# A change to a kernel

A Trainium2 kernel in Tile for eight cores. Each change is traced through the code before it is run; then its result is given, and at the end why.

## The inputs

From the reference program:

~~~python
kernel_name = 'mk_conv_preact_d1_conv_nhwc256_90a124'
_drawn_inputs = setup_float32
def setup_float32(seed: int = 0):
    np.random.seed(seed)
    _w = jnp.asarray
    def _rec_inputs():
        import jax
        import jax.numpy as jnp
        _gk = jax.random.key(0)
        x = -0.0003929 + 0.9999 * jax.random.normal(jax.random.fold_in(_gk, 1), (16, 64, 64, 256), jnp.float32)
        return x
    x = _rec_inputs()
    def _L0_conv_setup():
        import jax, jax.numpy as jnp
        import numpy as np
        B, H, W, C = (16, 64, 64, 256)
        key = jax.random.key(0)
        k1, k2, k3 = jax.random.split(key, 3)
        x = jax.random.normal(k1, (B, H, W, C), dtype=jnp.float32)
        W_qkv = jax.random.normal(k2, (C, 3 * C), dtype=jnp.float32) / np.sqrt(C)
        W_out = jax.random.normal(k3, (C, C), dtype=jnp.float32) / np.sqrt(C)
        b_out = jnp.zeros((C,), dtype=jnp.float32)
        return {'x': x, 'W_qkv': W_qkv, 'W_out': W_out, 'b_out': b_out}
    _L0_conv_all = _L0_conv_setup()
    _L0_conv_in = {k: v for k, v in _L0_conv_all.items() if k in ('W_qkv', 'W_out', 'b_out', )}
    del _L0_conv_all
    return {
        "x": x,
        "L0_conv_W_qkv": _L0_conv_in["W_qkv"],
        "L0_conv_W_out": _L0_conv_in["W_out"],
        "L0_conv_b_out": _L0_conv_in["b_out"],
    }
def setup_float32(seed=0):
    import zlib
    import numpy as np
    out = dict(_drawn_inputs(seed))
    spreads = {'L0_conv_b_out': (0.0, 0.1)}
    factors = {}
    for name, (base, spread) in spreads.items():
        noise = np.random.default_rng([zlib.crc32(name.encode()), seed]).standard_normal(out[name].shape)
        drawn = base * np.exp(spread * noise) if base else spread * noise
        out[name] = jnp.asarray(drawn.astype(out[name].dtype))
    for name, factor in factors.items():
        out[name] = (out[name] * factor).astype(out[name].dtype)
    return out
def setup_inputs():
    return {k: jnp.asarray(v).astype(jnp.bfloat16) for k, v in setup_float32(0).items()}
~~~

## The kernel

This version passes the check below.

~~~python
import re
import ml_dtypes
import numpy as np
from concourse import bass, mybir
from concourse.libnrt import PhysicalAddress, logical_to_physical_core_id
from concourse.replica_groups import get_dma_mask_from_physical
GROUPS = [list(range(8))]
WAVES = [4] * 8
LAND = 6
HALVES = 2
PIECES = tuple((i, i + 1) for i in range(7))
DEPTH = 4
BF = mybir.dt.bfloat16
F32 = mybir.dt.float32
ALU = mybir.AluOpType
ACTF = mybir.ActivationFunctionType
WARM = 15
LO, HI = 1e-20, 1e20
def _order():
    o = []
    text = """d0 warm tr00 tr01 x3 wa x3 sa0 s0 g0 tr10 x2 tr11 x3 d1 h100 bprep0 wb x2 w0 h101 b11 k00 sa1 k01 tr20 s1 g1 t00
        t01 send0 y0 d2 bprep1 w1 tr21 k10 bpreq0 b20 k11 b21 c00 c10 c20 ca0 t10 sa2 s2 g2 c30 t11 fh000 cb0 fh010 fh001
        send1 o000 bprep2 fh011 o001 f01 w2 z000 tr30 o010 k20 o011 z001 bpreq1 tr31 c01 c11 k21 h300 h301 c21 bpreq2 t20 h310 c31
        t21 send2 z010 z011 h311 sa3 ca1 cb1 f10 s3 g3 o10 f11 o11 tr40 bprep3 w3 c02 c12 z10 h400 tr41 h401"""
    last = len(WAVES) - 1
    for i in range(2, last + 1):
        p, n, q, u = i - 1, i + 1, i + 2, i + 3
        text += f" k{n}0" * (n <= last) + f" c0{i}" * (i > 2) + f" h{q}10 h{q}11 sa{q}" * (q <= last) + f" k{n}1" * (n <= last)
        text += f" c1{i}" * (i > 2) + " q" * (i == last) + f" s{q} g{q}" * (q <= last) + f" tr{u}0" * (u <= last)
        text += f" c2{i}" + f" bpreq{n} t{n}0" * (n <= last) + f" c3{i}" + f" t{n}1 send{n}" * (n <= last)
        text += f" h{u}00 h{u}01" * (u <= last) + f" z{p}1 ca{i} cb{i}" + f" bprep{q} w{q}" * (q <= last)
        text += f" f{i}0 o{i}0 f{i}1" + f" tr{u}1" * (u <= last) + f" o{i}1"
        text += f" z{i}0"
    text += f" v z{last}1 end"
    for s in text.split():
        m = re.fullmatch(r"(warm|end|wa|wb|sa|ca|cb|fh|send|bprep|bpreq|tr|c|[ktfodbxwhsgzyqvp])(\d*)", s)
        name, digits = m.groups()
        if name == "c":
            name, digits = "c" + digits[0], digits[1:]
        o.append((name, int(digits)) if name == "x" else (name, *(int(d) for d in digits)))
    return o
ORDER = _order()
def input_shard_spec():
    return {}
def _phys(arm, rank):
    chip0 = arm.logical - arm.logical % 8
    return logical_to_physical_core_id(chip0 + rank, arm.node_id_4, trn_type="TRN2")
def _fallback(tc, xrows, orows, *, ident, gmat, wqkv, wqT, wvo, wqs, bout, ones, ident2):
    nc = tc.nc
    X = mybir.AxisListType.X
    with (
        tc.sbuf_pool(name="fx", bufs=1) as fx,
        tc.sbuf_pool(name="fs", bufs=2) as fs,
        tc.psum_pool(name="fp", bufs=2) as fp,
        tc.psum_pool(name="fT", bufs=1) as fT,
        tc.For_i(0, 16, 1) as b,
    ):
        xt = fx.tile([128, 32, 258], BF, name="fxt")
        xT = fx.tile([128, 2, 4096], BF, name="fxT")
        kT = fx.tile([128, 2, 4096], F32, name="fkT")
        eT = fx.tile([128, 2, 4096], BF, name="feT")
        ex = fx.tile([128, 32, 256], BF, name="fex")
        res = fx.tile([128, 32, 256], BF, name="fres")
        nc.vector.memset(xt[:, :, 255:257], 1.0)
        nc.sync.dma_start(
            out=xt[:, :, 0:256], in_=xrows[bass.ds(b * 4096, 4096), :].rearrange("(p t) c -> p t c", t=32)
        )
        for j in range(32):
            ps = fp.tile([128, 2, 128], BF, name="fa")
            for cc in range(2):
                nc.tensor.transpose(ps[:, cc, :], xt[:, j, cc * 128 : (cc + 1) * 128], ident[:])
            nc.scalar.copy(xT[:, :, j * 128 : (j + 1) * 128], ps[:])
        bs = fs.tile([128, 2, 8, 6], F32, name="fbs")
        st = fs.tile([128, 2, 3], F32, name="fst")
        gst = fs.tile([128, 2, 3], F32, name="fgst")
        a = fs.tile([128, 2], F32, name="fa2")
        for cc in range(2):
            for h in range(8):
                nc.vector.bn_stats(bs[:, cc, h, :], xT[:, cc, h * 512 : (h + 1) * 512])
            nc.vector.bn_aggr(st[:, cc, 0:2], bs[:, cc, :, :].rearrange("p k s -> p (k s)"))
        nc.vector.tensor_tensor(st[:, :, 2], st[:, :, 0], st[:, :, 0], ALU.mult)
        ps = fp.tile([128, 2, 3], F32, name="fb")
        nc.tensor.matmul(
            ps[:].rearrange("p c s -> p (c s)"), lhsT=gmat[:], rhs=st[:].rearrange("p c s -> p (c s)"),
            start=True, stop=True,
        )
        nc.vector.tensor_copy(gst[:], ps[:])
        nc.vector.tensor_tensor(a[:], gst[:, :, 0], gst[:, :, 0], ALU.mult)
        nc.vector.tensor_tensor(a[:], gst[:, :, 2], a[:], ALU.subtract)
        nc.vector.tensor_tensor(a[:], gst[:, :, 1], a[:], ALU.add)
        nc.vector.tensor_scalar(a[:], a[:], 0.0, 1e-5, ALU.max, ALU.add)
        nc.scalar.activation(a[:], a[:], ACTF.Ln)
        nc.scalar.activation(a[:], a[:], ACTF.Exp, scale=-0.5)
        wk = fs.tile([128, 2, 256], BF, name="fwk")
        nm = fs.tile([128, 2], F32, name="fnm")
        mb = fs.tile([128, 2, 2], BF, name="fmb")
        bw = fs.tile([128, 2, 256], F32, name="fbw")
        nc.vector.tensor_scalar(nm[:], gst[:, :, 0], -1.0, None, ALU.mult)
        nc.vector.tensor_copy(mb[:, :, 0], gst[:, :, 0])
        nc.vector.tensor_scalar(mb[:, :, 1], mb[:, :, 0], -1.0, None, ALU.mult)
        for cc in range(2):
            nc.vector.tensor_scalar(wk[:, cc, :], wqkv[:, cc, 256:512], a[:, cc : cc + 1], None, ALU.mult)
            nc.vector.tensor_scalar(bw[:, cc, :], wqs[:], nm[:, cc : cc + 1], a[:, cc : cc + 1], ALU.mult, ALU.mult)
        mx = fs.tile([128, 2, 9], F32, name="fmx")
        for dc in range(2):
            for h in range(8):
                ps = fp.tile([128, 512], F32, name="fb")
                for cc in range(2):
                    nc.tensor.matmul(
                        ps[:], lhsT=wk[:, cc, dc * 128 : (dc + 1) * 128], rhs=xT[:, cc, h * 512 : (h + 1) * 512],
                        start=cc == 0, stop=cc == 1,
                    )
                nc.vector.tensor_copy(kT[:, dc, h * 512 : (h + 1) * 512], ps[:])
                nc.vector.reduce_max(mx[:, dc, h : h + 1], kT[:, dc, h * 512 : (h + 1) * 512], X)
            nc.vector.reduce_max(mx[:, dc, 8:9], mx[:, dc, 0:8], X)
            nc.vector.tensor_scalar(mx[:, dc, 8:9], mx[:, dc, 8:9], -1.0, None, ALU.mult)
            for h in range(8):
                nc.scalar.activation(
                    eT[:, dc, h * 512 : (h + 1) * 512], kT[:, dc, h * 512 : (h + 1) * 512], ACTF.Exp,
                    bias=mx[:, dc, 8:9],
                )
        for j in range(32):
            ps = fp.tile([128, 2, 128], BF, name="fa")
            for dc in range(2):
                nc.tensor.transpose(ps[:, dc, :], eT[:, dc, j * 128 : (j + 1) * 128], ident[:])
            nc.scalar.copy(ex[:, j, :].rearrange("p (d f) -> p d f", d=2), ps[:])
        rc = fs.tile([128, 2], F32, name="frc")
        tn = fs.tile([128, 2, 256], BF, name="ftn")
        for dc in range(2):
            T = fT.tile([128, 257], F32, name=f"fT{dc}")
            for j in range(32):
                nc.tensor.matmul(
                    T[:], lhsT=ex[:, j, dc * 128 : (dc + 1) * 128], rhs=xt[:, j, 0:257], start=j == 0, stop=j == 31
                )
            nc.vector.reciprocal(rc[:, dc : dc + 1], T[:, 256:257])
            nc.vector.tensor_scalar(tn[:, dc, :], T[:, 0:256], rc[:, dc : dc + 1], None, ALU.mult)
        rt = fs.tile([128, 2, 256], BF, name="frt")
        m2 = fs.tile([128, 2, 256], BF, name="fm2")
        bias = fs.tile([128, 256], F32, name="fbias")
        ps = fp.tile([128, 2, 256], F32, name="fb")
        for cc in range(2):
            for dc in range(2):
                nc.tensor.matmul(
                    ps[:, cc, :], lhsT=tn[:, dc, cc * 128 : (cc + 1) * 128], rhs=wqT[:, dc, :],
                    start=dc == 0, stop=dc == 1,
                )
        for cc in range(2):
            nc.vector.scalar_tensor_tensor(rt[:, cc, :], ps[:, cc, :], a[:, cc : cc + 1], bw[:, cc, :], ALU.mult, ALU.add)
        ps = fp.tile([128, 2, 256], F32, name="fb")
        for qc in range(2):
            for cc in range(2):
                nc.tensor.matmul(
                    ps[:, qc, :], lhsT=rt[:, cc, qc * 128 : (qc + 1) * 128], rhs=wvo[:, cc, :],
                    start=cc == 0, stop=cc == 1,
                )
        for qc in range(2):
            nc.vector.scalar_tensor_tensor(
                m2[:, qc, :], ps[:, qc, :], a[:, qc : qc + 1], ident2[:, qc, :], ALU.mult, ALU.add
            )
        ps = fp.tile([128, 256], F32, name="fb")
        nc.tensor.matmul(ps[:], lhsT=ones[0:1, 0:128], rhs=bout[:], start=True, stop=False)
        for i, rhs in ((0, ident2), (1, m2)):
            for qc in range(2):
                nc.tensor.matmul(
                    ps[:], lhsT=mb[:, qc, i : i + 1].to_broadcast([128, 128]), rhs=rhs[:, qc, :],
                    start=False, stop=i == 1 and qc == 1,
                )
        nc.scalar.copy(bias[:], ps[:])
        for j in range(32):
            ps = fp.tile([128, 256], F32, name="fb")
            for cc in range(2):
                nc.tensor.matmul(
                    ps[:], lhsT=xT[:, cc, j * 128 : (j + 1) * 128], rhs=m2[:, cc, :], start=cc == 0, stop=cc == 1
                )
            nc.vector.tensor_tensor(res[:, j, :], ps[:], bias[:], ALU.add)
        nc.sync.dma_start(
            out=orows[bass.ds(b * 4096, 4096), :].rearrange("(p t) c -> p t c", t=32), in_=res[:]
        )
def kernel(tc, ins, outs):
    nc = tc.nc
    x = ins["x"]
    out = outs[0]
    xrows = x.rearrange("b h w c -> (b h w) c")
    orows = out.rearrange("b h w c -> (b h w) c")
    pid = nc.sync.partition_id()
    gs = sorted({g for g in WAVES})
    ident_np = np.eye(128, dtype=np.float32).astype(ml_dtypes.bfloat16)
    g_np = np.kron(np.eye(16), np.ones((8, 8)) / 8.0).astype(np.float32)
    sel_np = np.zeros((8, 48, 4 * len(gs)), np.float32)
    for gi, g in enumerate(gs):
        for p in range(8):
            for r in range(8):
                if r // g == p // g:
                    for s in range(6):
                        sel_np[p, r * 6 + s, gi * 4 + s // 3 * 2 + min(s % 3, 1)] = 1.0 / g
    ident_d = nc.inline_tensor(ident_np, name="ident_c")
    g_d = nc.inline_tensor(g_np, name="gmat_c")
    sel_d = nc.inline_tensor(sel_np.reshape(8 * 48, 4 * len(gs)), name="sel_c")
    waves = []
    b0 = 0
    for g in WAVES:
        waves.append((g, b0, 4096 // g, 8 // g))
        b0 += 8 // g
    assert b0 == 16
    wave_first = []
    n = 0
    for g, b, n_w, nch in waves:
        wave_first.append(n)
        n += nch
    nw = len(waves)
    E = mybir.EngineType
    with tc.sbuf_pool(name="const", bufs=1) as cp:
        ident = cp.tile([128, 128], BF, name="ident")
        gmat = cp.tile([128, 128], F32, name="gmat")
        wqkv = cp.tile([128, 2, 768], BF, name="wqkv")
        wout = cp.tile([128, 2, 256], BF, name="wout")
        sel = cp.tile([48, 4 * len(gs)], F32, name="sel")
        bout = cp.tile([1, 256], BF, name="bout")
        ones = cp.tile([128, 512], BF, name="ones")
        ident2 = cp.tile([128, 2, 256], BF, name="ident2")
        wqT = cp.tile([128, 2, 256], BF, name="wqT")
        wvT = cp.tile([128, 2, 256], BF, name="wvT")
        wvo = cp.tile([128, 2, 256], BF, name="wvo")
        wqs = cp.tile([128, 256], F32, name="wqs")
        flag = cp.tile([1, 1], mybir.dt.int32, name="flag")
        with (
            tc.sbuf_pool(name="big", bufs=1) as bp,
            tc.sbuf_pool(name="xp", bufs=16) as xp,
            tc.sbuf_pool(name="xq", bufs=7) as xq,
            tc.sbuf_pool(name="wp", bufs=2) as wp,
            tc.sbuf_pool(name="ep", bufs=2) as ep,
            tc.sbuf_pool(name="op", bufs=4) as op,
            tc.psum_pool(name="pt", bufs=2) as pt,
            tc.psum_pool(name="pm", bufs=2) as pm,
            tc.psum_pool(name="pT", bufs=1) as pT,
        ):
            stl = [bp.tile([48, 128], F32, name=f"stl{w}") for w in range(nw)]
            tls = [
                bp.tile([128, g - 1, 2, 257], BF, name=f"tl{w}") if g > 1 else None
                for w, (g, b, n_w, nch) in enumerate(waves)
            ]
            lands = [bp.tile([128, 7, 1024], BF, name=f"land{i}") for i in range(LAND)]
            rland = bp.tile([128, 16], F32, name="rland")
            rall = bp.tile([128, 16], F32, name="rall")
            nc.gpsimd.memset(rland[:], 1.0)
            shared = [t[:] for t in (rland, *stl, *(t for t in tls if t is not None), *lands)]
            scratch = nc.dram_tensor("gate_scratch", [nw, 2], BF)
            xn, xT = [], []
            def load_chunk(w, k):
                g, b, n_w, nch = waves[w]
                t = xp.tile([128, 4, 258], BF, name="xn")
                nc.gpsimd.memset(t[:, :, 255:257], 1.0)
                src = xrows[bass.ds(pid * n_w + (b * 4096 + k * 512), 512), :]
                nc.sync.dma_start(out=t[:, :, 0:256], in_=src.rearrange("(p t) c -> p t c", t=4))
                xn.append(t)
            def load(i):
                if i == 0:
                    nc.scalar.dma_start(out=ident[:], in_=ident_d[:, :])
                    nc.scalar.dma_start(out=gmat[:], in_=g_d[:, :])
                    load_chunk(0, 0)
                    load_chunk(0, 1)
                    nc.sync.dma_start(out=wqkv[:], in_=ins["L0_conv_W_qkv"].rearrange("(c p) d -> p c d", p=128))
                    nc.sync.dma_start(out=sel[:], in_=sel_d[bass.ds(pid * 48, 48), :])
                    nc.sync.dma_start(out=wout[:], in_=ins["L0_conv_W_out"].rearrange("(c p) d -> p c d", p=128))
                    load_chunk(1, 0)
                    load_chunk(1, 1)
                    load_chunk(2, 0)
                    load_chunk(2, 1)
                    nc.sync.dma_start(out=bout[:], in_=ins["L0_conv_b_out"].rearrange("(o c) -> o c", o=1))
                    nc.gpsimd.memset(ident2[:], 0.0)
                    for c in range(2):
                        nc.gpsimd.tensor_copy(ident2[:, c, c * 128 : (c + 1) * 128], ident[:])
                else:
                    rest = [(w, k) for w in (range(3, 4) if i == 1 else range(4, nw)) for k in range(waves[w][3])]
                    for w, k in rest:
                        load_chunk(w, k)
            curT = []
            st_w = {}
            def new_T(first=False):
                T = [pT.tile([128, 512], F32, name=f"T{i}") for i in range(2)]
                if not first:
                    curT[:] = T
                    return T
                nc.tensor.matmul(
                    T[0][:, 257:512], lhsT=ones[:, 0:128], rhs=ones[:, 0:255], start=True, stop=True, skip_group_check=True
                )
                curT[:] = T
                return T
            def fill(n):
                for i in range(n):
                    nc.tensor.matmul(
                        curT[0][:, 257:512], lhsT=ones[:, 0:128], rhs=ones[:, 0:255], start=False, stop=True,
                        skip_group_check=True,
                    )
            def warm():
                nc.vector.memset(ones[:], 1.0)
                st_w[0] = {"T": new_T(True)}
                fill(WARM)
            def weights():
                for off, dst in ((0, wqT), (512, wvT)):
                    ps = pt.tile([128, 2, 256], BF, name="ptx")
                    for dc in range(2):
                        for cc in range(2):
                            nc.tensor.transpose(
                                ps[:, dc, cc * 128 : (cc + 1) * 128],
                                wqkv[:, cc, off + dc * 128 : off + (dc + 1) * 128],
                                ident[:],
                            )
                    nc.scalar.copy(dst[:], ps[:])
            def weights_b():
                ps = pt.tile([128, 2, 256], F32, name="ptx")
                for cc in range(2):
                    for ec in range(2):
                        nc.tensor.matmul(
                            ps[:, cc, :], lhsT=wvT[:, ec, cc * 128 : (cc + 1) * 128], rhs=wout[:, ec, :],
                            start=ec == 0, stop=ec == 1,
                        )
                nc.scalar.copy(wvo[:], ps[:])
                ps = pt.tile([128, 2, 256], F32, name="ptx")
                for dc in range(2):
                    nc.tensor.matmul(ps[:, 0, :], lhsT=ones[:, 0:128], rhs=wqT[:, dc, :], start=dc == 0, stop=dc == 1)
                nc.scalar.copy(wqs[:], ps[:, 0, :])
            bss = {}
            def tr(w, k):
                g, b, n_w, nch = waves[w]
                if k == 0:
                    bss[w] = wp.tile([128, 2, nch, 6], F32, name="bs")
                t = xn[wave_first[w] + k]
                tt = xq.tile([128, 2, 512], BF, name="xT")
                xT.append(tt)
                if w == 0:
                    for cc in range(2):
                        ps = pm.tile([128, 512], BF, name="mm") if k else pt.tile([128, 512], BF, name="ptx")
                        for j in range(4):
                            nc.tensor.transpose(
                                ps[:, j * 128 : (j + 1) * 128], t[:, j, cc * 128 : (cc + 1) * 128], ident[:]
                            )
                        nc.vector.bn_stats(bss[w][:, cc, k, :], ps[:])
                        nc.scalar.copy(tt[:, cc, :], ps[:])
                    return
                ps = pt.tile([128, 2, 512], BF, name="ptx")
                for j in range(4):
                    for cc in range(2):
                        nc.tensor.transpose(
                            ps[:, cc, j * 128 : (j + 1) * 128], t[:, j, cc * 128 : (cc + 1) * 128], ident[:]
                        )
                nc.scalar.copy(tt[:], ps[:])
            def bn_half(w, k, cc):
                nc.vector.bn_stats(bss[w][:, cc, k, :], xT[wave_first[w] + k][:, cc, :])
            def bn(w, k):
                tt = xT[wave_first[w] + k]
                for cc in range(2):
                    nc.vector.bn_stats(bss[w][:, cc, k, :], tt[:, cc, :])
            st_ps, st_x = {}, {}
            def stat_aggr(w):
                st = wp.tile([128, 2, 3], F32, name="st")
                for cc in range(2):
                    nc.vector.bn_aggr(st[:, cc, 0:2], bss[w][:, cc, :, :].rearrange("p k s -> p (k s)"))
                nc.vector.tensor_tensor(st[:, :, 2], st[:, :, 0], st[:, :, 0], ALU.mult)
                st_ps[w] = st
            def stat(w):
                st = st_ps[w]
                ps = curT[1][0:6, 260:388] if w not in (0, 2) else pm.tile([6, 128], F32, name="mm")
                nc.tensor.matmul(
                    ps[:], lhsT=st[:].rearrange("p c s -> p (c s)"), rhs=gmat[:], start=True, stop=True, skip_group_check=True
                )
                st_ps[w] = ps
            def stat_send(w):
                ps = st_ps[w]
                stx = wp.tile([6, 128], F32, name="stx")
                st_x[w] = stx
                nc.vector.tensor_copy(stx[:], ps[:])
                inc = cc_.remote_dma_broadcast_einops(
                    stl[w][:], stx[:], remote_sem=sem_st[w], repeat="R p f -> S (R p) f"
                )
                cc_.wait_inc(sem_st[w], inc, acquire=[stl[w][:]])
            def bprep(w):
                gi = gs.index(waves[w][0])
                ps = curT[1][:, 400:404].rearrange("p (c s) -> p c s", c=2) if w else pm.tile([128, 2, 2], F32, name="mm")
                nc.tensor.matmul(
                    ps[:].rearrange("p c s -> p (c s)"), lhsT=stl[w][:], rhs=sel[:, gi * 4 : gi * 4 + 4],
                    start=True, stop=True, skip_group_check=True,
                )
                gst = wp.tile([128, 2, 2], F32, name="gst")
                a = wp.tile([128, 2], F32, name="a")
                nc.vector.tensor_copy(gst[:], ps[:])
                nc.vector.tensor_tensor(a[:], gst[:, :, 0], gst[:, :, 0], ALU.mult)
                nc.vector.tensor_tensor(a[:], ps[:, :, 1], a[:], ALU.subtract)
                nc.vector.tensor_scalar(a[:], a[:], 0.0, 1e-5, ALU.max, ALU.add)
                nc.scalar.activation(a[:], a[:], ACTF.Ln)
                nc.scalar.activation(a[:], a[:], ACTF.Exp, scale=-0.5)
                st_w.setdefault(w, {}).update(gst=gst, a=a)
            def wscale(w):
                a = st_w[w]["a"]
                wk = wp.tile([128, 2, 256], BF, name="wk")
                for cc in range(2):
                    if w > 1:
                        nc.scalar.activation(wk[:, cc, :], wqkv[:, cc, 256:512], ACTF.Copy, scale=a[:, cc : cc + 1])
                    else:
                        nc.vector.tensor_scalar(wk[:, cc, :], wqkv[:, cc, 256:512], a[:, cc : cc + 1], None, ALU.mult)
                st_w[w]["wk"] = wk
            def bprep2(w):
                d = st_w[w]
                mb = wp.tile([128, 2, 2], BF, name="mb")
                bw = wp.tile([128, 2, 256], F32, name="bw")
                nm = wp.tile([128, 2], F32, name="nm")
                for cc in range(2):
                    nc.scalar.activation(nm[:, cc : cc + 1], d["gst"][:, cc, 0:1], ACTF.Copy, scale=d["a"][:, cc : cc + 1])
                nc.scalar.copy(mb[:, 0, :], d["gst"][:, :, 0])
                nc.scalar.activation(mb[:, 1, :], mb[:, 0, :], ACTF.Copy, scale=-1.0)
                for cc in range(2):
                    nc.scalar.activation(bw[:, cc, :], wqs[:], ACTF.Copy, scale=nm[:, cc : cc + 1])
                d.update(mb=mb, bw=bw)
            es = {}
            def kmm(w, k):
                tt, wk = xT[wave_first[w] + k], st_w[w]["wk"]
                kp = pm.tile([128, 4, 256], F32, name="mm")
                for j in range(4):
                    for cc in range(2):
                        nc.tensor.matmul(
                            kp[:, j, :], lhsT=tt[:, cc, j * 128 : (j + 1) * 128], rhs=wk[:, cc, :],
                            start=cc == 0, stop=cc == 1,
                        )
                e = ep.tile([128, 4, 256], BF, name="e")
                nc.scalar.activation(e[:], kp[:], ACTF.Exp)
                es[w, k] = e
            def tmm(w, k):
                nch = waves[w][3]
                if k == 0:
                    if w:
                        st_w[w]["T"] = new_T()
                T, e, t = st_w[w]["T"], es[w, k], xn[wave_first[w] + k]
                for j in range(4):
                    for dc in range(2):
                        nc.tensor.matmul(
                            T[dc][:, 0:257], lhsT=e[:, j, dc * 128 : (dc + 1) * 128], rhs=t[:, j, 0:257],
                            start=k == 0 and j == 0, stop=k == nch - 1 and j == 3,
                            skip_group_check=True,
                        )
            def done_T(w):
                cc_.wait_inc(
                    sem_lt[w], 16, acquire_for_writing=[st_w[w]["tx"][:]], block_collective=True
                )
            def tsend(w):
                g = waves[w][0]
                T, tl = st_w[w]["T"], tls[w]
                if g == 1:
                    return
                tx = wp.tile([128, 2, 257], BF, name="tx")
                nc.vector.tensor_copy(tx[:, 0, :], T[0][:, 0:257])
                nc.scalar.copy(tx[:, 1, :], T[1][:, 0:257])
                for arm in tc.SwitchCoreId([E.Pool], n=256):
                    r = arm.logical % 8
                    base = r - r % g
                    dsts, mask = [], 0xFFFF
                    for d in range(1, g):
                        ph = _phys(arm, base + ((r - base) ^ d))
                        pa = PhysicalAddress.from_phys(ph, node_id=arm.node_id_4)
                        mask &= get_dma_mask_from_physical(arm.pa.phys, ph)
                        dsts.append(bass.Dst(tl[:, d - 1, :, :], rid=pa.rid, pnc=pa.pnc, write_sem=sem_t[w].sem))
                    assert mask == 0xFFFF
                    cc_.remote_dma_fused(
                        [bass.RemoteDMATransfer(dma_engine_mask=mask, src=tx[:], dsts=dsts)], local_sem=sem_lt[w]
                    )
                    if w:
                        done_T(w - 1)
                cc_.wait_inc(sem_t[w], 16 * (g - 1), acquire=[tl[:]])
                st_w[w]["tx"] = tx
            def c0(w):
                d, tl = st_w[w], tls[w]
                dsum = wp.tile([128, 2, 1], F32, name="dsum")
                nc.vector.reduce_sum(
                    dsum[:, :, 0], tl[:, :, :, 256:257].rearrange("p i d o -> p d (i o)"), mybir.AxisListType.X
                )
                nc.vector.tensor_tensor(dsum[:], dsum[:], d["tx"][:, :, 256:257], ALU.add)
                nc.vector.reciprocal(rall[:, 2 * w : 2 * w + 2], dsum[:, :, 0])
            def c1(w):
                g = waves[w][0]
                d = st_w[w]
                tl = tls[w]
                rc = rall[:, 2 * w : 2 * w + 2]
                tn = wp.tile([128, 2, 256], BF, name="tn")
                d["tn"] = tn
                T = pt.tile([128, 2, 256], F32, name="ptx")
                for dc in range(2):
                    for i in range(g):
                        nc.tensor.matmul(
                            T[:, dc, :], lhsT=ident[:], rhs=d["tx"][:, dc, 0:256] if i == 0 else tl[:, i - 1, dc, 0:256],
                            start=i == 0, stop=i == g - 1,
                        )
                for dc in range(2):
                    nc.vector.tensor_scalar(tn[:, dc, :], T[:, dc, :], rc[:, dc : dc + 1], None, ALU.mult)
            def c2(w):
                d = st_w[w]
                ps = pt.tile([128, 2, 256], F32, name="ptx")
                rt = wp.tile([128, 2, 256], BF, name="rt")
                for cc in range(2):
                    for dc in range(2):
                        nc.tensor.matmul(
                            ps[:, cc, :], lhsT=d["tn"][:, dc, cc * 128 : (cc + 1) * 128], rhs=wqT[:, dc, :],
                            start=dc == 0, stop=dc == 1,
                        )
                for cc in range(2):
                    nc.vector.scalar_tensor_tensor(
                        rt[:, cc, :], ps[:, cc, :], d["a"][:, cc : cc + 1], d["bw"][:, cc, :], ALU.mult, ALU.subtract
                    )
                d["rt"] = rt
            def c3(w):
                d = st_w[w]
                ps = pt.tile([128, 2, 256], F32, name="ptx")
                for qc in range(2):
                    for cc in range(2):
                        nc.tensor.matmul(
                            ps[:, qc, :], lhsT=d["rt"][:, cc, qc * 128 : (qc + 1) * 128], rhs=wvo[:, cc, :],
                            start=cc == 0, stop=cc == 1,
                        )
                m2 = wp.tile([128, 2, 256], BF, name="m2")
                for qc in range(2):
                    nc.vector.scalar_tensor_tensor(
                        m2[:, qc, :], ps[:, qc, :], d["a"][:, qc : qc + 1], ident2[:, qc, :], ALU.mult, ALU.add
                    )
                d["m2"] = m2
            def c4a(w):
                d = st_w[w]
                mb = d["mb"]
                ps = pt.tile([128, 256], F32, name="ptx")
                nc.tensor.matmul(ps[:], lhsT=ones[0:1, 0:128], rhs=bout[:], start=True, stop=False)
                for qc in range(2):
                    nc.tensor.matmul(ps[:], lhsT=mb[:, 0, qc : qc + 1].to_broadcast([128, 128]), rhs=ident2[:, qc, :], start=False, stop=False)
                d["bp"] = ps
            def c4b(w):
                d = st_w[w]
                mb, m2, ps = d["mb"], d["m2"], d["bp"]
                for qc in range(2):
                    nc.tensor.matmul(ps[:], lhsT=mb[:, 1, qc : qc + 1].to_broadcast([128, 128]), rhs=m2[:, qc, :], start=False, stop=qc == 1)
                bias = wp.tile([128, 1, 256], F32, name="bias")
                nc.scalar.copy(bias[:, 0, :], ps[:])
                d["bias"] = bias
            def rsend():
                for arm in tc.SwitchCoreId([E.Pool], n=256):
                    r = arm.logical % 8
                    if r == 0:
                        cc_.wait_entry_barrier(synchronizes=[rland[:]])
                        cc_.wait_inc(sem_r, 8, acquire=[rland[:]])
                    elif r == 4:
                        root = _phys(arm, 0)
                        mask = get_dma_mask_from_physical(arm.pa.phys, root)
                        if mask == 0xFFFF:
                            mask = 0xAAAA
                        pa = PhysicalAddress.from_phys(root, node_id=arm.node_id_4)
                        cc_.remote_dma(
                            rland[:], rall[:], remote_sem=sem_r, pid=pa.pnc, routing_id=pa.rid, dma_engine_mask=mask,
                            local_sem=sem_lr,
                        )
            def verify():
                ok = bp.tile([128, 2, 16], F32, name="ok")
                oks = bp.tile([128, 1], F32, name="oks")
                onef = bp.tile([128, 1], F32, name="onef")
                nc.vector.memset(onef[:], 1.0)
                for i, t in enumerate((rall, rland)):
                    nc.vector.tensor_scalar(ok[:, i, :], t[:], HI, None, ALU.is_le)
                    nc.vector.scalar_tensor_tensor(ok[:, i, :], t[:], LO, ok[:, i, :], ALU.is_ge, ALU.mult)
                nc.vector.reduce_sum(oks[:], ok[:].rearrange("p i w -> p (i w)"), mybir.AxisListType.X)
                ps = pt.tile([1, 1], F32, name="ptx")
                nc.tensor.matmul(ps[:], lhsT=oks[:], rhs=onef[:], start=True, stop=True)
                nc.vector.tensor_scalar(flag[:], ps[:], 4095.5, None, ALU.is_lt)
                st_w["flag"] = nc.values_load(flag[0:1, 0:1], min_val=0, max_val=1)
            fps = {}
            mines = []
            def parts(i):
                return 2 if i < HALVES else 1
            def done_o(i):
                cc_.wait_inc(sem_lo[i], 8 * parts(i), acquire_for_writing=[mines[i][:]], block_collective=True)
            def end():
                for arm in tc.SwitchCoreId([E.Pool], n=256):
                    done_T(nw - 1)
                    if arm.logical % 8 == 4:
                        cc_.wait_inc(sem_lr, 8, acquire_for_writing=[rall[:]], block_collective=True)
                    if arm.logical % 8:
                        done_o(14)
                        done_o(15)
            def fin(w, k):
                g, b, n_w, nch = waves[w]
                d = st_w[w]
                tt = xT[wave_first[w] + k]
                fp = pm.tile([128, 4, 256], F32, name="mm")
                for j in range(4):
                    for cc in range(2):
                        nc.tensor.matmul(
                            fp[:, j, :], lhsT=tt[:, cc, j * 128 : (j + 1) * 128], rhs=d["m2"][:, cc, :],
                            start=cc == 0, stop=cc == 1,
                        )
                fps[w, k] = fp
            def fin_half(w, cc, h):
                tt = xT[wave_first[w]]
                if cc == 0:
                    fps[w, 0, h] = pm.tile([128, 2, 256], F32, name="mm")
                for j in (2 * h, 2 * h + 1):
                    nc.tensor.matmul(
                        fps[w, 0, h][:, j % 2, :], lhsT=tt[:, cc, j * 128 : (j + 1) * 128], rhs=st_w[w]["m2"][:, cc, :],
                        start=cc == 0 and j % 2 == 0, stop=cc == 1, skip_group_check=True,
                    )
            def out_chunk(w, k, h=0):
                i = wave_first[w] + k
                nh = parts(i)
                if h == 0:
                    mines.append(op.tile([128, 1024], BF, name="mine"))
                mine, land = mines[i], lands[i % LAND]
                fp = fps[w, k, h][:] if (w, k, h) in fps else fps[w, k][:, h * 4 // nh : (h + 1) * 4 // nh, :]
                n = 1024 // nh
                cols = slice(h * n, (h + 1) * n)
                nc.vector.tensor_tensor(
                    mine[:, cols].rearrange("p (t c) -> p t c", c=256), fp,
                    st_w[w]["bias"][:].to_broadcast([128, 4 // nh, 256]), ALU.add,
                )
                s = sem_o[i] if h == 0 else sem_p[i]
                if i >= LAND:
                    up = cc_.remote_sem_update_broadcast(sem_f[i - LAND], release=[land[:]])
                    cc_.wait_inc(
                        sem_f[i - LAND], up.ins.remote_sem_inc(), acquire_for_writing=[land[:]], block_collective=True
                    )
                for arm in tc.SwitchCoreId([E.Pool], n=256):
                    r = arm.logical % 8
                    if r == 0:
                        cc_.wait_entry_barrier(synchronizes=[land[:, :, cols]])
                        cc_.wait_inc(s, 7 * 8, acquire=[land[:, :, cols]])
                        continue
                    root = _phys(arm, 0)
                    mask = get_dma_mask_from_physical(arm.pa.phys, root)
                    if mask == 0xFFFF:
                        mask = 0x5555 if r % 2 else 0xAAAA
                    pa = PhysicalAddress.from_phys(root, node_id=arm.node_id_4)
                    cc_.remote_dma(
                        land[:, r - 1, cols], mine[:, cols], remote_sem=s, pid=pa.pnc, routing_id=pa.rid,
                        dma_engine_mask=mask, local_sem=sem_lo[i],
                    )
                    if i >= 2:
                        done_o(i - 2)
                if h == nh - 1:
                    with tc.If(pid == 0):
                        paced(
                            nc.sync.dma_start(
                                out=region(w, k)[:, 0:1, :], in_=mine[:].rearrange("p (o f) -> p o f", o=1)
                            )
                        )
            def region(w, k):
                g, b, n_w, nch = waves[w]
                return orows[b * 4096 : b * 4096 + 8 * n_w, :].rearrange(
                    "(r k p t) c -> k p r (t c)", r=8, k=nch, p=128, t=4
                )[k]
            def gate(w):
                nc.sync.dma_start(out=scratch[w : w + 1, :], in_=st_w[w]["tx"][0:1, 0, 0:2])
            stores = []
            def paced(store):
                if len(stores) >= DEPTH:
                    tc.add_manual_dep(
                        store.ins, stores[-DEPTH],
                        mybir.DependencyInfo(mybir.DependencyClass.Sync, mybir.DependencyReason.DATA),
                        reason="bounded store queue",
                    )
                stores.append(store.ins.name)
            def store_land(w, k, h=0):
                i = wave_first[w] + k
                n = 1024 // parts(i)
                cols = slice(h * n, (h + 1) * n)
                with tc.If(pid == 0):
                    for p0, p1 in PIECES[:: parts(i)]:
                        p1 = min(p0 + parts(i), 7)
                        paced(
                            nc.sync.dma_start(
                                out=region(w, k)[:, p0 + 1 : p1 + 1, cols], in_=lands[i % LAND][:, p0:p1, cols]
                            )
                        )
            nc.scalar.preload_act_table_set("natural_log_exp_and_others")
            n_f = 16 - LAND
            with (
                tc.collective(replica_groups=GROUPS, shared_outs=shared, sems=3 * nw + 34 + n_f + 7) as cc_,
                tc.manual_schedule(engines={E.PE, E.DVE, E.Activation, E.Pool, E.SP}),
            ):
                sem_st = cc_.sems[0:nw]
                sem_t = cc_.sems[nw : 2 * nw]
                sem_o = cc_.sems[2 * nw : 2 * nw + 16]
                sem_f = cc_.sems[2 * nw + 16 : 2 * nw + 16 + n_f]
                sem_lo = cc_.sems[2 * nw + 16 + n_f : 2 * nw + 32 + n_f]
                sem_lt = cc_.sems[2 * nw + 32 + n_f : 3 * nw + 32 + n_f]
                sem_r, sem_lr, *sem_p = cc_.sems[3 * nw + 32 + n_f :]
                for name, *args in ORDER:
                    {"d": load, "warm": warm, "tr": tr, "b": bn, "x": fill, "w": wscale, "sa": stat_aggr, "s": stat, "g": stat_send, "wa": weights, "wb": weights_b, "h": bn_half, "bprep": bprep, "bpreq": bprep2,
                     "k": kmm, "t": tmm, "send": tsend, "c0": c0, "c1": c1, "c2": c2, "c3": c3, "ca": c4a, "cb": c4b, "fh": fin_half, "f": fin,
                     "o": out_chunk, "z": store_land, "y": gate, "end": end, "q": rsend, "v": verify}[name](*args)
        with tc.If(st_w["flag"] != 0):
            _fallback(
                tc, xrows, orows, ident=ident, gmat=gmat, wqkv=wqkv, wqT=wqT, wvo=wvo, wqs=wqs, bout=bout, ones=ones,
                ident2=ident2,
            )
~~~

## The check

Each version is built for the chip and then run in the instruction-level simulator with its race detector on. The run must end, and the outputs must be finite and agree with the reference within bounds. A version can fail by a data race, a semaphore race, a deadlock, NaN or inf, wrong values, a read of memory that it has not written, or a refusal by the build. The simulator fills memory that was never written with NaN and refuses most reads of bytes that still belong to an earlier tile. Tile gives a tile its slot at its first write; tiles of one tag take their slots in the order in which the code first writes them, while other ready work may be reordered; a deadlock over slots is found when the kernel is built.

## Change 1, to the kernel above

~~~diff
--- before.py
+++ after.py
@@ -7,7 +7,7 @@
 GROUPS = [list(range(8))]
 WAVES = [4] * 8
 LAND = 6
-HALVES = 2
+HALVES = 5
 PIECES = tuple((i, i + 1) for i in range(7))
 DEPTH = 4
 BF = mybir.dt.bfloat16
@@ -37,7 +37,13 @@
         name, digits = m.groups()
         if name == "c":
             name, digits = "c" + digits[0], digits[1:]
-        o.append((name, int(digits)) if name == "x" else (name, *(int(d) for d in digits)))
+        args = tuple(int(d) for d in digits)
+        if name == "x":
+            args = (int(digits),)
+        if name in ("o", "z") and len(args) == 2 and 2 * args[0] + args[1] < HALVES:
+            o += [(name, *args, 0), (name, *args, 1)]
+        else:
+            o.append((name, *args))
     return o
 ORDER = _order()
 def input_shard_spec():
@@ -634,7 +640,7 @@
                         land[:, r - 1, cols], mine[:, cols], remote_sem=s, pid=pa.pnc, routing_id=pa.rid,
                         dma_engine_mask=mask, local_sem=sem_lo[i],
                     )
-                    if i >= 2:
+                    if i >= 2 and h == 0:
                         done_o(i - 2)
                 if h == nh - 1:
                     with tc.If(pid == 0):
~~~

### Trace

1. The diff, hunk by hunk.
 - `HALVES = 5`: `parts(i)` becomes 2 for chunks 2, 3 and 4. It feeds `done_o`, `out_chunk`, `store_land`, `sem_p[i]` and the strides over `PIECES`.
 - `_order`: two-digit `o` and `z` entries with `2 * args[0] + args[1] < HALVES` become two entries with h = 0 and 1; `x` is handled separately.
 - `out_chunk`: `done_o(i - 2)` now runs only when `h == 0`. It touches `sem_lo` and the `mine` slots.

2. Does the parser expand exactly chunks 2, 3 and 4? Every wave has g = 4, so nch = 2 and `wave_first[w] = 2w`, matching the index in the test. Wave 0 already uses three digits (`o000`, `z011`), so `len(args) == 2` skips it. `o10` gives 2, `o11` gives 3, `o20` gives 4: expanded. `o21` gives 5: single, and `parts(5)` is 1. The z entries follow: `z10`, then `z11` (as `z{p}1` at i = 2), then `z20`. `x2` still gives `("x", 2)`, and `c10` still becomes `c1` with argument 0. Every chunk with two parts gets two calls of each kind.

3. Does `sem_p` reach index 4? With nw = 8 and n_f = 10 the collective asks for 24 + 34 + 10 + 7 = 75 semaphores. The tail starts at 24 + 32 + 10 = 66, so it has 9 entries: `sem_r`, `sem_lr` and seven for `sem_p`. Indices 0 to 4 exist. The request stays at 75, against the 256 on the core, of which some are reserved.

4. Operands of chunk 2. At h = 0, `mines` gets its third entry, so `mines[2]` is right; h = 1 appends nothing. The key `(1, 0, 0)` is not in `fps`, so `fps[1, 0][:, 0:2, :]` is taken, then `2:4`. Bias broadcasts to [128, 2, 256], and the destination is 512 columns viewed as (2, 256). VectorE adds one PSUM operand and one SBUF operand and writes SBUF, which is legal. The `mm` tile lives until the second add. `o10` is two adjacent entries before `f11`; nothing between them asks for an `mm` slot.

5. Is the local completion count right? Each half sends with `local_sem=sem_lo[i]` on a mask of eight engines, so two halves give 16. `done_o(2)` waits for `8 * parts(2)` = 16. It is called at i = 4, h = 0, after both sends of chunk 2 were issued. Middle trip: i = 5 calls `done_o(3)`, 16. i = 6 calls `done_o(4)`, 16; i = 7 calls `done_o(5)`, 8. Last: `end` calls 14 and 15, 8 each. Without the `h == 0` guard, chunks 2 to 4 would wait twice on the same value; with it each `sem_lo` has one wait. The only wait demands the full sum, so a mixture of increments from both halves cannot satisfy it early.

6. Can core 0 see the wrong half? h = 0 raises `sem_o[i]`, h = 1 raises `sem_p[i]`, each by 7 × 8 = 56, and core 0 waits for 56 on each with `acquire=[land[:, :, cols]]`. The semaphores are distinct and each wait covers its own columns. The DMA page of the Trainium skill warns against two DMAs in flight sharing one semaphore when a partial count is waited for; both waits here need every increment.

7. Could the second add overwrite bytes in flight? h = 1 writes `mine` columns 512:1024 while the h = 0 send reads 0:512: disjoint. `op` has four slots; `mine` 6 reuses the slot of `mine` 2, whose `done_o(2)` ran at chunk 4. On core 0 the store of `mine` sits under `h == nh - 1`, after both adds.

8. Stores. `PIECES[::2]` starts at 0, 2, 4, 6 and gives 0:2, 2:4, 4:6, 6:7; each call writes 512 columns. Both calls cover seven ranks × 1024 columns, once. `paced` counts any number of stores; each depends at most on an earlier one, so no cycle arises.

9. Landing reuse. Chunk 8 takes `lands[2]`: `release=[land[:]]` comes after both halves of `z10`, at the end of the prefix text. Chunk 10 takes `lands[4]`, after `z20`. Could Pool lock up? Chunks 2 to 5 have no `sem_f` wait, and the extra core 0 waits depend on peers' sends, which depend only on `done_o` of sends already issued.

10. Weighing: nothing failed. The riskiest new access is the second half's send from `mine` into `land` for chunks 2 to 4; it is closed by `8 * parts(i)` in `done_o` and by `s = sem_o[i] if h == 0 else sem_p[i]`. The forecast is a pass, with a small remainder for builder limits that the printed lines do not show.

Verdict before the run: it passes the check (chance of passing: 90 in 100).

### Result

The version passed the check.

## Why change 1 passed

A near version deadlocked:

~~~text
concourse.bass_interp.DeadlockException: Deadlock detected!
 Core 6 deadlocked waiting for Sem177 (DVE_88), sem=102 is_ge 209 in instruction I-15618
 Core 6 deadlocked waiting for Sem143 (collective_42_88), sem=16 is_ge 32 in instruction I-20829
~~~

From that version to this one:

~~~diff
--- before.py
+++ after.py
@@ -641,5 +641,5 @@
                         dma_engine_mask=mask, local_sem=sem_lo[i],
                     )
-                    if i >= 2:
+                    if i >= 2 and h == 0:
                         done_o(i - 2)
                 if h == nh - 1:
~~~

The place most easily broken is the doubled call of `out_chunk`. Chunks 2, 3 and 4 now run it twice, and its tail calls `done_o(i - 2)`. The guard `if i >= 2 and h == 0:` keeps that to one call per chunk.

A settled tool fact decides the case: `wait_inc` announces a gain in count. A second call on one semaphore therefore asks for a further 16, not the same 16 again.

The near version lacks the guard, so chunk 2 calls `done_o(0)` at both halves. Chunk 0 has two parts, so each call announces `8 * parts(0)` = 16, or 32 in all, while its two sends add 8 + 8 = 16. The message reads `sem=16 is_ge 32` on `collective_42_88`. `sem_lo` starts at `2 * nw + 16 + n_f` = 16 + 16 + 10 = 42, so this is `sem_lo[0]`. With `block_collective=True` the wait runs on Pool and holds core 6's later sends. The other wait, on the semaphore `DVE_88` with 102 against 209, is likely a consequence.

Before the change `HALVES` was 2, so every chunk with i >= 2 had one part and one call; the bare `if i >= 2:` was enough. Each `sem_lo` now again has one announcement, equal to what its sends add.

On a chip. No chip run of this version is shown, and a pass in the simulator leaves that open.

The trace in hindsight. The forecast was right. Step 5 decided it: one `done_o` per chunk, 16 for chunks 0 to 4 and 8 afterwards.

Step 5 is false in "would wait twice on the same value". The second wait asks for 32 while `sem_lo[0]` stops at 16, so the guard prevents a deadlock. Step 10 accordingly names other lines as the closing ones and leaves the guard out.

Step 9 is too narrow in "depend only on `done_o`": a peer's send also follows its own add into `mine`, and `done_T` is a further Pool wait on sends already issued. Its answer about Pool still holds, because core 0's `wait_inc` without `block_collective` does not itself hold Pool, and the peers' sends that it counts wait for nothing that core 0 issues behind it.

Step 5 also rests on an unprinted result: "a mask of eight engines" holds for the printed constants `0x5555` and `0xAAAA`, but `get_dma_mask_from_physical` is not shown. The pass settles that its counts fit in the simulator.

The recounted numbers hold: 75 semaphores, a tail of 9, 56 per half at core 0, and landing slots 2 and 4 for chunks 8 and 10.

To carry over. When a change makes a per-chunk function run once per half, count how often each `wait_inc` inside it is announced, and compare the sum of the announcements on each semaphore with what its sends add.
